# A change to a kernel

A Trainium2 kernel in raw Bass. Each change is traced through the code before it is run; then its result is given, and at the end why.

## The inputs

From the reference program:

~~~python
kernel_name = 'mk_decoder_postln_d2_seqx_r4_aec3b8'
~~~

The reference program's inputs, by name, type and shape:

~~~text
x: float32 [32, 128, 256]
ctx_1024: float32 [32, 128, 256]
mask_BxS2_bk0: bool [32, 128]
L0_attn_a_param: float32 [256]
L0_attn_w_in: float32 [8, 32, 32]
L0_attn_b_in: float32 [8, 32]
L0_attn_w_a: float32 [8, 32, 32]
L0_attn_b_a: float32 [8, 32]
L0_xattn_Wq: float32 [256, 256]
L0_xattn_Wk: float32 [256, 256]
L0_xattn_Wv: float32 [256, 256]
L0_ffn_wg: float32 [256, 8]
L0_ffn_w1: float32 [8, 256, 1024]
L0_ffn_b1: float32 [8, 1024]
L0_ffn_w2: float32 [8, 1024, 256]
L0_ffn_b2: float32 [8, 256]
L1_attn_wq: float32 [256, 2, 128]
L1_attn_wk: float32 [256, 2, 128]
L1_attn_wv: float32 [256, 2, 128]
L1_attn_wo: float32 [2, 128, 256]
L1_xattn_Wq: float32 [256, 256]
L1_xattn_bq: float32 [256]
L1_xattn_Wk: float32 [256, 256]
L1_xattn_bk: float32 [256]
L1_xattn_Wv: float32 [256, 256]
L1_xattn_bv: float32 [256]
L1_xattn_Wo: float32 [256, 256]
L1_xattn_bo: float32 [256]
L1_ffn_hasher_w: float32 [32, 256]
L1_ffn_keys: float32 [64, 32]
L1_ffn_values_down: float32 [64, 256, 32]
L1_ffn_values_up: float32 [64, 32, 256]
L1_ffn_scale: float32 [1]
~~~

## The kernel

This version passes the check below. Parts that the changes do not touch are left out, as marked.

~~~python
from contextlib import ExitStack
import numpy as np
import concourse.bass as bass
from concourse import mybir
F32 = mybir.dt.float32
BF16 = mybir.dt.bfloat16
F32R = mybir.dt.float32r
I32 = mybir.dt.int32
U8 = mybir.dt.uint8
ALU = mybir.AluOpType
ACT = mybir.ActivationFunctionType
AX = mybir.AxisListType.X
P = 128
B, S, D = 32, 128, 256
NC_ = D // P
UB = 2
T = UB * S
# ... lines 18 to 27 left out
NH, HD = 16, 16
# ... lines 29 to 73 left out
    at, parts, where = 0, [], {}
# ... lines 75 to 79 left out
class Arena:
    def __init__(self, nc, start, tile, size):
        self.nc, self.start, self.tile, self.size, self.at = nc, start, tile, size, 0
    def reset(self, at=0):
        self.at = at
    def take(self, shape, rounded=None):
        n = int(np.prod(shape[1:]))
        if rounded:
            self.at = -(-self.at // 8) * 8
        assert self.at + n <= self.size, (self.at + n, self.size)
        self.at += n
        if rounded:
            return self.view(rounded, self.at - n, shape)
        return self.shaped(self.tile[:, self.at - n:self.at], shape)
    def view(self, name, at, shape):
        n = int(np.prod(shape[1:]))
        tile = self.nc.alloc_sbuf_tensor_at(name, [P, n], F32R, offset=self.start + 4 * at)
        return self.shaped(tile[:, :], shape)
# ... lines 98 to 107 left out
        self.fixed = isinstance(i, int)
# ... lines 109 to 116 left out
    def back(self, k):
        return Unit(self.i, self.c - k, self.m)
# ... lines 119 to 131 left out
def done(eng, sem, u, per=1):
    if u.fixed and u.n < 0:
        return
    eng.wait_ge(sem, (u.n + 1) * per)
# ... lines 136 to 143 left out
def decoder(nc, a, where, out):
    ctx = ExitStack()
    with ctx:
# ... lines 147 to 149 left out
        def sem(name):
            in_use.append(nc.alloc_semaphore(name))
            return in_use[-1]
# ... lines 153 to 155 left out
        def bank(k):
            return psum[:, k, :]
# ... lines 158 to 178 left out
        w = {n: arena_w.take([P, NC_, D]) for n in
             ("L0_xattn_Wq", "L0_xattn_Wk", "L0_xattn_Wv", "L1_attn_wq", "L1_attn_wk", "L1_attn_wv",
# ... lines 181 to 198 left out
        ARENA_X, ARENA_Y = 23040, 14464
        arena_x = Arena(nc, -(-nc.sbuf_base // 32) * 32, sb("arena_x", [P, ARENA_X]), ARENA_X)
        arena_y = Arena(nc, -(-nc.sbuf_base // 32) * 32, sb("arena_y", [P, ARENA_Y]), ARENA_Y)
# ... lines 202 to 221 left out
        at = 0
# ... lines 223 to 229 left out
        for g, name in enumerate(("L0_attn_w_in", "L0_attn_w_a")):
# ... lines 231 to 239 left out
        for name in ("L1_attn_wq", "L1_attn_wk", "L1_attn_wv"):
# ... lines 241 to 255 left out
        def add(engine, part):
            phases[engine].append(part)
        def run_layer():
            with nc.Block() as block:
                @block.sync
                def _(eng):
                    for part in phases["sync"]:
                        part(eng)
                @block.tensor
                def _(eng):
                    for part in phases["tensor"]:
                        part(eng)
                @block.scalar
                def _(eng):
                    for part in phases["scalar"]:
                        part(eng)
                @block.vector
                def _(eng):
                    for part in phases["vector"]:
                        part(eng)
                @block.gpsimd
                def _(eng):
                    for part in phases["gpsimd"]:
                        part(eng)
# ... lines 280 to 398 left out
        def chunks(ap):
            return ap.rearrange("p (c t) -> p c t", c=NC_)
# ... lines 401 to 406 left out
        def low_part(dst, src, high):
            return nc.vector.tensor_tensor(dst, src, high.bitcast(F32), ALU.subtract)
        def matmul_split(dst, left, right, start, stop):
            for k, (a_, b_) in enumerate(((0, 0), (0, 1), (1, 0))):
                ins = nc.tensor.matmul(dst, left[a_], right[b_], start=start and k == 0, stop=stop and k == 2,
                                       skip_group_check=True)
            return ins
# ... lines 414 to 427 left out
        arena_y.reset(12800)
        A["r2"] = arena_y.take([P, UB, D])
        A["sc"] = arena_y.take([P, 2, UB, S])
# ... lines 431 to 473 left out
        def a_tensor(pe):
            pe.wait_ge(s_vec, 1)
            pe.wait_ge(s_mask, 1)
            def project(dst, name, src, par=False):
                for m in range(NC_):
                    for c in range(NC_):
                        ws = w[name][:, c, m::2] if par else w[name][:, c, m * P:(m + 1) * P]
                        ins = nc.tensor.matmul(dst[:, m * T:(m + 1) * T], ws, src[:, c, :],
                                               start=(c == 0), stop=(c == NC_ - 1))
                return ins
            def step(t):
# ... lines 485 to 515 left out
                if u4:
# ... lines 517 to 520 left out
                    project(bank(5), "L0_xattn_Wk", A["cF"][:, u4.p], par=True).then_inc(a_k, 1)
# ... lines 522 to 528 left out
                if u4:
                    done(pe, a_x1F, u4)
                    done(pe, a_qp, u4.back(1), 2)
                    project(bank(4), "L0_xattn_Wq", A["x1F"][:, u4.p], par=True).then_inc(a_q, 1)
# ... lines 533 to 572 left out
        def a_scalar(act):
            act.wait_ge(s_setup, N_DECAY)
            act.wait_ge(a_init, 2)
            def step(t):
# ... lines 577 to 608 left out
                if u6:
                    done(act, aT_x2, u6)
                    done(act, a_logit, u6.back(2))
                    nc.scalar.activation(A["x2F"][:, u6.p], chunks(bank(0)), ACT.Copy).then_inc(a_x2F, 1)
                if u3:
                    done(act, aT_x1, u3)
                    done(act, a_q, u3.back(2))
                    nc.scalar.activation(A["x1F"][:, u3.p], chunks(bank(1)), ACT.Copy).then_inc(a_x1F, 1)
                if u6:
                    done(act, a_logit, u6)
                    nc.scalar.activation(logits[:, bass.ds(u6.n * UB, UB), :],
                                         bank(7)[:, 256:256 + UB * E0].rearrange("p (b e) -> p b e", e=E0),
                                         ACT.Copy).then_inc(a_lg, 1)
                if u4:
                    done(act, a_v, u4)
                    done(act, a_ret, u4.back(2))
                    nc.scalar.activation(A["v"][:, u4.p], seqs(bank(6)), ACT.Copy).then_inc(a_vs, 1)
                if u3:
# ... lines 627 to 629 left out
                    nc.scalar.activation(A["cF"][:, u3.p], chunks(bank(3)), ACT.Copy).then_inc(a_cF, 1)
                if u0:
                    done(act, aT_x, u0)
                    done(act, a_r1, u0.back(2))
                    nc.scalar.activation(A["xF"][:, u0.p], chunks(bank(2)), ACT.Copy).then_inc(a_xF, 1)
# ... lines 635 to 773 left out
        arena_y.reset(10240)
        KV["cF"] = arena_y.take([P, 4, NC_, T])
# ... lines 776 to 780 left out
        def r_vector(dve):
# ... lines 782 to 801 left out
            assert k[0] == RV_GAP
# ... lines 803 to 829 left out
            for part in range(R_PARTS):
                at = slice(part * n, (part + 1) * n)
# ... lines 832 to 837 left out
                first = (part * n) % B
# ... lines 839 to 854 left out
            nc.tensor.matmul(bank(0), table("before"), oh, start=True, stop=True)
            nc.tensor.matmul(bank(1), table("ones"), oh, start=True, stop=True).then_inc(r_rank, 1)
        def r_slot_rows(pe, part):
            pe.wait_ge(r_oh, 2 * (part + 1))
            n = KB // R_PARTS
            for k in range(part * n, (part + 1) * n):
                ins = nc.tensor.matmul(bank(6)[:, 0:NB + 1], R["lane_oh"][:, k, :], R["block_id"][:, k, :],
                                       start=(k == 0), stop=(k == KB - 1))
            if part == R_PARTS - 1:
# ... lines 864 to 890 left out
        def kv_scalar(act):
            def step(u):
                done(act, kv_p, u)
                landed4(act, kv_st, u.back(4))
                nc.scalar.activation(KV["kv"][:, u.c % 4, 0], bank(2 + 2 * u.p), ACT.Copy).then_inc(kv_s, 1)
                nc.scalar.activation(KV["kv"][:, u.c % 4, 1], bank(3 + 2 * u.p), ACT.Copy).then_inc(kv_s, 1)
# ... lines 897 to 922 left out
        arena_y.reset()
# ... lines 924 to 930 left out
        M["w"] = arena_y.take([P, 2, 2, WN])
        M["w_high"] = arena_y.view("m_w_high", 0, [P, 2, 2, WN])
        M["w1_low"] = arena_y.take([P, 2, WN], "m_w1_low")
        M["w2_low"] = arena_x.take([P, 2, WN], "m_w2_low")
        M["piece"] = arena_y.take([P, WN // 4], "m_piece")
# ... lines 936 to 1014 left out
        def m_scalar(act):
            def step(t):
# ... lines 1017 to 1033 left out
                if u0:
                    done(act, m_T, u0)
                    done(act, m_hp, u0.back(2), HC)
                    for c in range(NC_):
                        nc.scalar.activation(M["xF"][:, u0.p, 0, c, :], bank(c), ACT.Copy).then_inc(m_xh, 1)
            pipelined(act, TILES, 1, step, unroll=4, peel=4)
        M_BEFORE = 4
        def split_piece(dve, v, which, k):
# ... lines 1042 to 1046 left out
            nc.vector.tensor_copy(M["piece"], M["w"][:, buf, which, at]).then_inc(m_wa, 1)
            dve.wait_ge(m_wa, n + 1)
            low_part(low, M["w"][:, buf, which, at], M["piece"]).then_inc(m_wb, 1)
            dve.wait_ge(m_wb, n + 1)
            nc.vector.tensor_copy(M["w_high"][:, buf, which, at], M["piece"].bitcast(F32)).then_inc(m_ws, 1)
        def m_vector(dve):
            def step(t):
                u = t.at(1, TILES)
                if u:
                    v = u.back(-2)
                    more = not (v.fixed and v.n >= TILES)
                    if u.c % 2 == 0:
                        done(dve, m_hs, u.back(3), HC)
                        nc.vector.tensor_scalar(b1_e[:, (u.c // 2) % 2, :],
                                                vec[:, bass.ds(u.div(2) * HC + V_B1, HC)], 0.0, None,
                                                ALU.add).then_inc(m_b1, 1)
                    for m in range(HC):
                        if m == 0:
                            done(dve, m_yp, u.back(1))
                        dve.wait_ge(m_hh, u.n * HC + (m + 1))
                        low_part(M["h"][:, 1, m, :], M["hr"][:, m % 4, :], M["h"][:, 0, m, :]).then_inc(m_hl, 1)
                        if more and m % 2 == 1:
                            if m == 1:
                                dve.wait_ge(m_w[(v.c // 2) % 2], (v.div(4) + 1) * 32)
                            split_piece(dve, v, u.c % 2, m // 2)
                u0 = t.at(0, TILES)
                if u0:
                    done(dve, m_hp, u0.back(2), HC)
                    for c in range(NC_):
                        dve.wait_ge(m_xh, u0.n * NC_ + (c + 1))
                        low_part(M["xF"][:, u0.p, 1, c, :], bank(c), M["xF"][:, u0.p, 0, c, :]).then_inc(m_xF, 1)
                if u:
                    done(dve, m_yp, u)
                    landed(dve, m_st, u.back(2))
                    for k in range(2):
                        nc.vector.tensor_tensor(M["y"][:, u.p, 2 * k:2 * k + 2, :], seqs(bank(6 + k)),
                                                b2_b[:, bass.ds(u.div(2), 1), :].broadcast_to([P, 2, D]),
                                                ALU.add).then_inc(m_y, 1)
            for k in range(M_BEFORE, 2 * PIECES):
                split_piece(dve, Unit(0, 0), k // PIECES, k % PIECES)
            pipelined(dve, TILES, 1, step, unroll=4, peel=4)
        add("sync", m_sync)
        add("gpsimd", m_gpsimd)
        add("tensor", m_tensor)
        add("scalar", m_scalar)
        add("vector", m_vector)
        def m_end(sp):
            for k in range(2):
                sp.wait_ge(m_st[k], 16 * (TILES // 2))
        add("sync", m_end)
        run_layer()
        arena_y.reset()
        C = {}
        for n in ("x2", "v", "x4"):
# ... lines 1101 to 1107 stand in the diff
        C["t2k"] = arena_y.take([P, H1, T])
        C["e"] = arena_y.take([P, 2, UB * H1, S])
        C["pT"] = arena_y.take([P, UB * H1, S])
        C["oF"] = arena_y.take([P, H1, T])
        C["r"] = arena_y.take([P, UB, D])
        C["r4"] = arena_y.take([P, UB, D])
        C["mx"] = arena_y.take([P, UB * H1])
        C["sum"] = arena_y.take([P, 2, UB * H1])
        C["less"] = arena_y.take([P, UB * H1])
        C["rec"] = arena_y.take([P, UB * H1])
        c_idx_t = sb("c_idx_t", [P, 2, TOP0, UB], I32)
        C_st3, C_st4 = sb("C_st3", [P, UB, 12]), sb("C_st4", [P, UB, 12])
# ... lines 1120 to 1125 stand in the diff
            sem("c_" + n) for n in ("qt", "qr", "kt", "kr", "mx", "sub", "sum", "p", "r4"))
        ln3 = [sem("ln3_" + n) for n in ("st", "ag", "rs", "out")]
        ln4 = [sem("ln4_" + n) for n in ("st", "ag", "rs", "out")]
        c_x3, c_x4 = ln3[3], ln4[3]
        C_LAG = 5
        KV_REST = UNITS - KV_FIRST
        arena_x.reset(9216)
        KV["cF_rest"] = arena_x.take([P, KV_REST, NC_, T])
        arena_x.reset(13312)
        KV["kv_rest"] = arena_x.take([P, 4, 2, NC_ * T])
        kr_in, kr_st = [sem(f"kr_in_{k}") for k in range(KV_REST)], [sem(f"kr_st_{k}") for k in range(4)]
        kr_p, kr_s = sem("kr_p"), sem("kr_s")
        def kv_rest_load(sp, k):
            sp.dma_start(KV["cF_rest"][:, k].rearrange("p c t -> p (c t)"),
                         cF_d[KV_FIRST + k]).then_inc(kr_in[k], 16)
        def kv_rest_tensor(pe):
            for k in range(KV_REST):
                pe.wait_ge(kr_in[k], 16)
                done(pe, kr_s, Unit(0, k - 2), 2)
                project_features(bank(4 + 2 * (k % 2)), "L1_xattn_Wk", KV["cF_rest"][:, k])
                project_rows(bank(5 + 2 * (k % 2)), "L1_xattn_Wv", KV["cF_rest"][:, k]).then_inc(kr_p, 1)
            pe.wait_ge(kr_s, 2 * KV_REST)
        def kv_rest_scalar(act):
            for k in range(KV_REST):
                act.wait_ge(kr_p, k + 1)
                landed4(act, kr_st, Unit(0, k - 4, 4))
                for j in range(2):
                    nc.scalar.activation(KV["kv_rest"][:, k % 4, j], bank(4 + 2 * (k % 2) + j),
                                         ACT.Copy).then_inc(kr_s, 1)
                act.wait_ge(kr_s, 2 * (k + 1))
                act.dma_start(kv_d[KV_FIRST + k], KV["kv_rest"][:, k % 4]).then_inc(kr_st[k % 4], 16)
        def c_sync(sp):
            def step(t):
                if t.fixed and t.n < 2:
                    for k in ((0, 1), range(2, KV_REST))[t.n]:
                        kv_rest_load(sp, k)
                u = t.at(0, UNITS)
                if u:
                    done(sp, c_mix, u.back(2), 2)
                    sp.dma_start(C["x2"][:, u.p], x2_u[u.n]).then_inc(c_in[u.p], 16)
                u = t.at(5, UNITS)
                if u:
                    done(sp, c_x4, u)
                    sp.dma_start(x4_u[u.n], C["x4"][:, u.p]).then_inc(c_st[u.p], 16)
                if t.fixed and t.n == 0:
                    sp.dma_start(X["mask_u8"], a["mask"].rearrange("(a b) s -> a (b s)", a=1)
                                 .broadcast_to([P, B * S])).then_inc(x_mask_in, 16)
                if t.fixed and t.n == UNITS:
                    for k in range(4):
                        sp.wait_ge(kr_st[k], 16 * ((KV_REST + 3 - k) // 4))
                    for k in range(E_EARLY):
                        e_load(sp, Unit(0, k, 4))
            pipelined(sp, UNITS, C_LAG, step, unroll=4)
        def ln_shift(dve, u, stats, sems):
            done(dve, sems[0], u, 2)
            done(dve, sems[2], u.back(1), 2)
            nc.vector.tensor_scalar(stats[:, :, 9:10], stats[:, :, 7:8], LN_EPS, None, ALU.add)
            nc.vector.tensor_scalar(stats[:, :, 10:11], stats[:, :, 6:7], -1.0, None, ALU.mult).then_inc(sems[1], 1)
        def root_and_shift(pool, u, stats, sems):
            done(pool, sems[1], u)
            done(pool, sems[3], u.back(1))
            nc.gpsimd.tensor_tensor(stats[:, :, 8:9], stats[:, :, 9:10], minus_half[:, :, :], ALU.pow).then_inc(sems[2], 1)
            pool.wait_ge(sems[2], u.n * 2 + 1)
            nc.gpsimd.tensor_tensor(stats[:, :, 11:12], stats[:, :, 10:11], stats[:, :, 8:9],
                                    ALU.mult).then_inc(sems[2], 1)
        def ln_result(act, u, src, dst, stats, sems):
            done(act, sems[2], u, 2)
            for b in range(UB):
                ins = nc.scalar.activation(dst[:, b, :], src[:, b, :], ACT.Identity, scale=stats[:, b, 8:9],
                                           bias=stats[:, b, 11:12])
            ins.then_inc(sems[3], 1)
        def c_gpsimd(pool):
            def rope_sum(u, dst, t2, s_t, s_r):
                done(pool, s_t, u)
                nc.gpsimd.tensor_tensor(dst[0:64], dst[0:64], t2[0:64], ALU.add).then_inc(s_r, 1)
            def step(t):
                u, u0, u1, u4 = t.at(0, UNITS), t.at(1, UNITS), t.at(2, UNITS), t.at(5, UNITS)
                if u4:
                    root_and_shift(pool, u4, C_st4, ln4)
                if u:
                    landed(pool, c_y, u.back(2), 4)
                    nc.gpsimd.tensor_copy(c_idx_t[:, u.p], slot_g[:, :, bass.ds(u.n * UB, UB)]).then_inc(c_idx, 1)
                    done(pool, c_idx, u)
                    carry(pool, 2)
                    done(pool, c_mix, u.back(2), 2)
                    carry(pool, 3)
                    for k in range(TOP0):
                        for b in range(UB):
                            nc.gpsimd.indirect_dma_start(
                                out=C["y"][:, u.p, k, b, :], out_offset=None, in_=y_d,
                                in_offset=bass.IndirectOffsetOnAxis(ap=c_idx_t[:, u.p, k, b:b + 1], axis=0),
                                ).then_inc(c_y[u.p], 16)
                if u0:
                    root_and_shift(pool, u0, C_st3, ln3)
                if u1:
                    rope_sum(u1, C["q"][:, u1.p], C["t2q"], c_qt, c_qr)
                    rope_sum(u1, C["k"], C["t2k"], c_kt, c_kr)
                if t.fixed and t.n == UNITS + 3:
                    e_prepare(pool, Unit(0, 0, 4))
            pipelined(pool, UNITS, C_LAG, step, unroll=4)
        def heads(ap):
            return ap.rearrange("p (n s) -> p n s", s=S)
        def c_tensor(pe):
            kv_rest_tensor(pe)
            def project(u, k, name, s_out, read):
                for r in read:
# ... lines 1232 to 1245 stand in the diff
                    done(pe, c_pTs, u3.back(1))
                    for n in range(UB * H1):
# ... lines 1248 to 1255 stand in the diff
                    done(pe, c_q2, u2)
                    done(pe, c_k2, u2)
                    done(pe, c_ex, u2.back(1))
                    nc.tensor.matmul(bank(4), ident_bf[:, :],
                                     causal_bf[:, None, :].broadcast_to([P, UB * H1, S]), start=True, stop=False,
                                     skip_group_check=True)
                    for b in range(UB):
                        for h in range(H1):
                            n = b * H1 + h
                            ins = nc.tensor.matmul(bank(4)[:, n * S:(n + 1) * S],
                                                   C["q"][:, u2.p, h, b * S:(b + 1) * S],
                                                   C["k"][:, h, b * S:(b + 1) * S], start=False,
                                                   stop=(n == UB * H1 - 1), skip_group_check=True)
                    ins.then_inc(c_S, 1)
# ... lines 1270 to 1276 stand in the diff
                    done(pe, c_os, u3.back(1))
                    for b in range(UB):
                        for h in range(H1):
                            ins = nc.tensor.matmul(bank(6)[:, h * T + b * S:h * T + (b + 1) * S],
                                                   C["v"][:, u3.p, b, h * P:(h + 1) * P],
                                                   C["pT"][:, b * H1 + h, :], start=True, stop=True)
                    ins.then_inc(c_o, 1)
                if u1:
# ... lines 1285 to 1292 stand in the diff
                    done(pe, c_os, u3)
                    for b in range(UB):
                        for h in range(H1):
                            ins = nc.tensor.matmul(bank(7)[:, b * D:(b + 1) * D], C["oF"][:, h, b * S:(b + 1) * S],
                                                   w["L1_attn_wo"][:, h, :], start=(h == 0), stop=(h == H1 - 1))
                    ins.then_inc(c_wo, 1)
                if t.fixed and t.n == UNITS + 2:
                    e_query(pe, Unit(0, 0, 4), 1)
            pipelined(pe, UNITS, C_LAG, step, unroll=4)
        def c_scalar(act):
            kv_rest_scalar(act)
            def step(t):
                u0, u1, u2, u3, u4 = (t.at(k, UNITS) for k in (1, 2, 3, 4, 5))
# ... lines 1306 to 1312 stand in the diff
                    nc.scalar.activation(C["pT"], heads(bank(5)), ACT.Copy).then_inc(c_pTs, 1)
                if u4:
                    landed(act, c_st, u4.back(2))
                    ln_result(act, u4, C["r4"], C["x4"][:, u4.p], C_st4, ln4)
                if u1:
                    done(act, c_q, u1)
                    done(act, c_S, u1.back(2))
                    nc.scalar.activation(C["q"][64:P, u1.p], bank(1)[64:P, :].rearrange("p (h t) -> p h t", h=H1),
                                         ACT.Copy).then_inc(c_q2, 1)
                if u3:
                    done(act, c_o, u3)
                    done(act, c_wo, u3.back(1))
                    nc.scalar.activation(C["oF"], chunks(bank(6)), ACT.Copy).then_inc(c_os, 1)
                if u2:
                    done(act, c_sub, u2)
                    done(act, c_pT, u2.back(2))
                    done(act, c_sum, u2.back(2))
                    for n in range(UB * H1):
                        ins = nc.scalar.activation(C["e"][:, u2.p, n, :], heads(bank(4))[:, n, :], ACT.Exp,
                                                   scale=1.0 / P, bias=C["less"][:, n:n + 1],
                                                   accum_out=C["sum"][:, u2.p, n:n + 1])
                    ins.then_inc(c_ex, 1)
                if t.fixed and t.n == UNITS + 2:
                    e_take_turned(act, Unit(0, 0, 4), 0)
                if u1:
                    done(act, c_k, u1)
                    done(act, c_S, u1.back(1))
                    nc.scalar.activation(C["k"][64:P], bank(2)[64:P, :].rearrange("p (h t) -> p h t", h=H1),
                                         ACT.Copy).then_inc(c_k2, 1)
                if u0:
                    done(act, c_r4, u0.back(4))
                    ln_result(act, u0, C["r"], C["x3"][:, u0.c % 4], C_st3, ln3)
                if u2:
                    done(act, c_sum, u2)
                    for n in range(UB * H1):
                        ins = nc.scalar.activation(C["e"][:, u2.p, n, :], C["e"][:, u2.p, n, :], ACT.Copy,
                                                   scale=C["rec"][:, n:n + 1])
                    ins.then_inc(c_p, 1)
                if u1:
                    done(act, c_v, u1)
                    done(act, c_o, u1.back(2))
                    nc.scalar.activation(C["v"][:, u1.p], seqs(bank(3)), ACT.Copy).then_inc(c_vs, 1)
                if t.fixed and t.n == UNITS + 2:
                    e_take_query(act, Unit(0, 0, 4), 1)
                if t.fixed and t.n == UNITS + 3:
                    e_keys(act, Unit(0, 0, 4))
            pipelined(act, UNITS, C_LAG, step, unroll=4)
        def c_vector(dve):
            def rope_products(src, dst, t2, s_t):
                s3 = heads(src)
                d3, t3 = heads(dst.rearrange("p h t -> p (h t)")), heads(t2.rearrange("p h t -> p (h t)"))
                def tb(name, lo, hi):
                    return table(name)[lo:hi, None, :].broadcast_to([hi - lo, UB * H1, S])
# ... lines 1366 to 1371 stand in the diff
                        C["r"][:, b, :], C["y"][:, u.p, k, b, :], gates[:, k, bass.ds(u.n * UB + b, 1)],
                        C["x2"][:, u.p, b, :] if k == 0 else C["r"][:, b, :], ALU.mult, ALU.add)
                ins.then_inc(c_mix, 1)
            def step(t):
                u0, u1, u2, u4 = (t.at(k, UNITS) for k in (1, 2, 3, 5))
                if u4:
                    done(dve, c_wo, u4)
                    done(dve, c_x4, u4.back(1))
                    nc.vector.tensor_tensor(C["r4"], seqs(bank(7)), C["x3"][:, u4.c % 4], ALU.add).then_inc(c_r4, 1)
                    done(dve, c_r4, u4)
# ... lines 1382 to 1387 stand in the diff
                    done(dve, c_x3, u0.back(1))
                    mix(u0, 0)
                    dve.wait_ge(c_mix, u0.n * 2 + 1)
                    mix(u0, 1)
                    dve.wait_ge(c_mix, u0.n * 2 + 2)
                    ln_bn(dve, u0, C["r"], C_st3, ln3)
                    ln_moments(dve, u0, C_st3, ln3, cell=1)
                    ln_shift(dve, u0, C_st3, ln3)
                if u1:
                    done(dve, c_q, u1)
                    done(dve, c_S, u1.back(2))
                    done(dve, c_qr, u1.back(1))
                    rope_products(bank(1), C["q"][:, u1.p], C["t2q"], c_qt)
                if u2:
                    done(dve, c_S, u2)
                    nc.vector.tensor_reduce(C["mx"], heads(bank(4)), AX, ALU.max, negate=True).then_inc(c_mx, 1)
                    done(dve, c_mx, u2)
                    done(dve, c_ex, u2.back(1))
                    nc.vector.tensor_scalar(C["less"], C["mx"], 1.0 / P, None, ALU.mult).then_inc(c_sub, 1)
                if u1:
                    done(dve, c_k, u1)
                    done(dve, c_S, u1.back(1))
                    done(dve, c_kr, u1.back(1))
                    rope_products(bank(2), C["k"], C["t2k"], c_kt)
                if u2:
                    done(dve, c_ex, u2)
                    done(dve, c_p, u2.back(1))
                    nc.vector.reciprocal(C["rec"], C["sum"][:, u2.p]).then_inc(c_sum, 1)
                if t.fixed and t.n == UNITS + 2:
                    for k in range(4):
                        dve.wait_ge(kr_st[k], 16 * ((KV_REST + 3 - k) // 4))
                    e_constants(dve)
            pipelined(dve, UNITS, C_LAG, step, unroll=4)
        add("sync", c_sync)
        add("gpsimd", c_gpsimd)
        add("tensor", c_tensor)
        add("scalar", c_scalar)
        add("vector", c_vector)
        arena_x.reset()
        VW = 2 * HD
        X = {}
        X["x4"] = arena_x.take([P, 2, UB, D])
        X["kv"] = arena_x.take([P, 2, 2, NC_ * T])
        X["x4F"] = arena_x.take([P, NC_, T])
        X["mask_u8"] = arena_x.take([P, B * S // 4]).bitcast(U8)
        X["q"] = arena_x.take([P, 2, NC_, T])
        X["k"] = arena_x.take([P, 2, 2, NC_ * T])
        X["mask"] = arena_x.take([P, T]).bitcast(BF16).rearrange("p (u t) -> p u t", u=2)
        X["mask_key"] = arena_x.take([P, 2, UB])
        X["mx"] = arena_x.take([P, 2, P])
        X["mT"] = arena_x.take([P, 2, P], "x_less_max")
# ... lines 1439 to 1444 stand in the diff
        X["r"] = arena_x.take([P, UB, D])
        X["rec"] = arena_x.take([P, NC_, S])
        X["half"] = arena_x.take([P, 2, VW])
        x_mask_in, x_mask, x_mkey = sem("x_mask_in"), sem("x_mask"), sem("x_mkey")
        X_st = sb("X_st", [P, UB, 10])
        x_in, x_st = sem2("x_in"), sem2("x_st")
        x_xT, x_q, x_S, x_mxT, x_less, x_pv, x_wo = (
            sem("x_" + n) for n in ("xT", "q", "S", "mxT", "less", "pv", "wo"))
        x_xF, x_qs, x_ks, x_ex, x_mT = (
            sem("x_" + n) for n in ("xF", "qs", "ks", "ex", "mT"))
        x_vs, x_mx, x_rec, x_at, x_r, x_xb, x_one = (
            sem("x_" + n) for n in ("vs", "mx", "rec", "at", "r", "xb", "one"))
        ln5 = [sem("ln5_" + n) for n in ("st", "ag", "rs", "out")]
        x_x5 = ln5[3]
        E_LAG, E_TAIL = 4, 2
        def seq_done(eng, s, u, b, per=1, k=None):
            if u.fixed and u.n < 0:
                return
            if b < 0:
                u, b = u.back(1), b + 2
                if u.fixed and u.n < 0:
                    return
            eng.wait_ge(s, u.n * (2 * per) + (b * per + (per if k is None else k)))
        E_EARLY = 2
        def e_load(sp, u):
            done(sp, x_xb, u.back(2))
            done(sp, x_xT, u.back(2))
            landed(sp, c_st, u)
            sp.dma_start(X["x4"][:, u.p], x4_u[u.n]).then_inc(x_in[u.p], 16)
            done(sp, x_ks, u.back(2), 4)
            done(sp, x_vs, u.back(2))
            sp.dma_start(X["kv"][:, u.p], kv_d[u.n]).then_inc(x_in[u.p], 16)
        def e_store(sp, u):
            done(sp, x_x5, u)
            sp.dma_start(x5_u[u.n], X["x5"][:, u.p]).then_inc(x_st[u.p], 16)
        def e_sync(sp):
            def step(t):
                u = t.at(0, UNITS)
                if u and not (u.fixed and u.n < E_EARLY):
                    e_load(sp, u)
                if t.fixed and t.n == 1:
                    for k in range(2):
                        sp.wait_ge(c_st[k], 16 * per_parity)
                    d_weights(sp)
                u = t.at(4, UNITS)
                if u:
                    e_store(sp, u)
                if t.fixed and t.n == UNITS - 1:
                    d_load(sp, Unit(0, 0, 4))
                    d_load(sp, Unit(0, 1, 4))
            pipelined(sp, UNITS, E_LAG, step, unroll=4, peel=4, tail=E_TAIL)
            e_store(sp, Unit(0, UNITS - 2, 4))
            for part, per in ((x_ks, 4), (x_vs, 1), (x_q, 1), (x_mask, 1), (x_xb, 1)):
                sp.wait_ge(part, UNITS * per)
# ... lines 1499 to 1534 left out
        def e_take_turned(act, u, k):
            done(act, x_xT, u)
            done(act, x_q, u.back(1))
            nc.scalar.activation(X["x4F"], chunks(bank(k)), ACT.Copy).then_inc(x_xF, 1)
# ... lines 1539 to 1544 left out
        def e_keys(act, u):
            landed(act, x_in, u, 2)
            seq_done(act, x_less, u.back(2), 1, 2)
            for par, name in enumerate(("even_heads", "odd_heads")):
# ... lines 1549 to 1556 left out
        D0, D1 = Unit(0, 0, 4), Unit(0, 1, 4)
        def e_tensor(pe):
            for part in (c_os, c_ex, c_pTs):
                pe.wait_ge(part, UNITS)
            pe.wait_ge(x_one, 6)
            def scores(u, b):
                seq_done(pe, x_mT, u, b - 1)
                for quad in range(4):
                    row = slice(32 * quad, 32 * quad + 1)
                    nc.tensor.matmul(bank(quad), mask_one[row, :],
                                     X["mask"][row, u.p, None, b * S:(b + 1) * S].broadcast_to([1, 4, S]),
                                     start=True, stop=False, skip_group_check=True)
                for c in range(NC_):
                    for quad in range(4):
                        rows = slice(32 * quad, 32 * quad + 32)
                        ins = nc.tensor.matmul(bank(quad)[:, c * 2 * S:(c + 1) * 2 * S],
                                               X["q"][rows, u.p, c, b * S:(b + 1) * S],
                                               X["k"][rows, u.p, :, c * T + b * S:c * T + (b + 1) * S],
                                               start=False, stop=(c == 1), skip_group_check=True)
                ins.then_inc(x_S, 1)
            def turn_max(u, b):
                seq_done(pe, x_mx, u, b)
                nc.tensor.transpose(bank(0)[:, 0:P], X["mx"][:, b, :], ident).then_inc(x_mxT, 1)
            def keys_first(u, b, half):
                seq_done(pe, x_mT, u, b)
                seq_done(pe, x_ex, u, b, 2, 1) if half else seq_done(pe, x_ex, u, b - 1, 2)
                for j in range(4):
                    for quad in (2 * half, 2 * half + 1):
                        rows = slice(32 * quad, 32 * quad + 32)
                        nc.tensor.matmul(bank(4 + quad % 2)[:, j * S:(j + 1) * S], X["pick"][rows, j, :],
                                         X["mT"][rows, b, :], start=(j == 0), stop=False, skip_group_check=True)
                for j in range(4):
                    c, par = divmod(j, 2)
                    for quad in (2 * half, 2 * half + 1):
                        rows = slice(32 * quad, 32 * quad + 32)
                        ins = nc.tensor.matmul(bank(4 + quad % 2)[:, j * S:(j + 1) * S],
                                               X["k"][rows, u.p, par, c * T + b * S:c * T + (b + 1) * S],
                                               X["q"][rows, u.p, c, b * S:(b + 1) * S],
                                               start=False, stop=(j == 3), skip_group_check=True)
                ins.then_inc(x_less, 1)
            def values(u, b):
                seq_done(pe, x_ex, u, b, 2)
                seq_done(pe, x_at, u, b - 1)
                for c in range(NC_):
                    for par in range(2):
                        for kind in range(2):
                            for quad in range(4):
                                at = (4 * quad + 2 * c + par) * S
                                left = (X["v"][:, u.p, b, 8 * c + 2 * quad + par, :], X["half"][:, par, :])[kind]
                                ins = nc.tensor.matmul(
                                    bank(7)[32 * quad:32 * quad + 32, (kind * NC_ + c) * S:(kind * NC_ + c + 1) * S],
                                    left, X["eT"][:, b, at:at + S],
                                    start=(c == par == kind == 0), stop=(c == par == kind == 1), skip_group_check=True)
                ins.then_inc(x_pv, 1)
# ... lines 1611 to 1617 stand in the diff
                    done(pe, x_ks, u1, 4)
                    done(pe, x_mask, u1)
                    scores(u1, 0)
                if u3:
                    if u1:
                        done(pe, x_qs, u1)
                    else:
                        done(pe, d_hF, D0)
                    e_output(pe, u3)
                if u2:
                    keys_first(u2, 1, 0)
                    if not u1:
                        seq_done(pe, x_mx, u2, 1)
                        d_similar(pe, D0)
                    done(pe, x_vs, u2)
                    values(u2, 0)
                if u1:
                    turn_max(u1, 0)
                if u2 and not u1:
                    seq_done(pe, x_mT, u2, 1)
                    d_turn(pe, D1, 0)
                if u2:
                    keys_first(u2, 1, 1)
                if u2 and not u1:
                    d_hash(pe, D1, 1)
                if u1:
                    scores(u1, 1)
                if u0 and not (u0.fixed and u0.n == 0):
                    done(pe, x_r, u0.back(3))
                    done(pe, x_qs, u0.back(1))
                    e_turn(pe, u0, 6)
                if u1 and not u0:
                    done(pe, x_r, u3)
                    done(pe, x_qs, u1)
                    d_turn(pe, D0, 6)
                if u1:
                    keys_first(u1, 0, 0)
                if u2:
                    values(u2, 1)
                if u2 and not u1:
                    d_weights_turn(pe, D0)
                    d_similar(pe, D1)
                if u1:
                    turn_max(u1, 1)
                if u0 and not (u0.fixed and u0.n == 0):
                    e_query(pe, u0, 6)
                if u1 and not u0:
                    d_hash(pe, D0, 6)
                if u1:
                    keys_first(u1, 0, 1)
            pipelined(pe, UNITS, E_LAG, step, unroll=4, peel=4, tail=E_TAIL)
        def e_scalar(act):
            def exps(u, b, half):
# ... lines 1671 to 1675 left out
            def less_rows(u, b):
                seq_done(act, x_mxT, u, b)
                seq_done(act, x_less, u.back(1), b, 2)
                nc.scalar.activation(X["mT"][:, b, :], bank(0)[:, 0:P], ACT.Copy).then_inc(x_mT, 1)
# ... lines 1680 to 1802 left out
        arena_y.reset()
# ... lines 1804 to 1806 left out
        K["v"] = arena_y.take([P, 2, VN])
        K["v_high"] = arena_y.view("d_v_high", 0, [P, 2, VN])
        K["vd_low"] = arena_y.take([P, VN], "d_vd_low")
        K["piece"] = arena_y.take([P, VN // SL], "d_piece")
        K["th"] = arena_y.take([P, 2, 2, T])
# ... lines 1812 to 1828 left out
        assert arena_x.at <= 4608
        arena_x.reset(4608)
        K["gP"] = arena_x.take([P, 4, 2, 2 * T], "d_g_parts")
        assert arena_x.at <= 4608 + 4356
# ... lines 1833 to 1853 left out
        def d_split(dve, which, k):
# ... lines 1855 to 1860 left out
            low_part((K["vd_low"], K["vu_low"])[which][:, at], K["v"][:, which, at], K["piece"]).then_inc(d_vb, 1)
# ... lines 1862 to 1938 left out
        def d_tensor(pe):
# ... lines 1940 to 1942 left out
            def up(u, s):
# ... lines 1944 to 1948 left out
                for k in range(2):
                    for b in range(UB):
                        at = k * T + b * S
                        ins = matmul_split(bank(6 + u.p)[:, b * D:(b + 1) * D],
                                           [K["gP"][:, s % 4, part, at:at + S] for part in range(2)],
# ... lines 1954 to 1956 left out
            def step(t):
                u0, u1, u2, u3 = (t.at(k, UNITS) for k in range(4))
                for s in range(SL):
                    if u2:
# ... lines 1961 to 1965 left out
                        for k in range(2):
                            j = 2 * s + k
                            for c in range(NC_):
                                ins = matmul_split(bank(2 + s % 4)[:, k * T:(k + 1) * T],
                                                   [x[:, c, j * P:(j + 1) * P] for x in down],
                                                   [K["x5P"][:, u2.p, part, c, :] for part in range(2)],
# ... lines 1972 to 1990 left out
        def d_take_turned(act, u, k):
# ... lines 1992 to 1994 left out
            nc.scalar.activation(K["x5F"][:, u.p], chunks(bank(k)), ACT.Copy).then_inc(d_xF, 1)
        def d_take_hash(act, u, k):
            done(act, d_h, u)
            done(act, d_sim, u.back(1))
            nc.scalar.activation(K["hF"], bank(k)[0:PD, 0:T], ACT.Copy).then_inc(d_hF, 1)
        def d_take_similar(act, u):
            done(act, d_sim, u)
            done(act, d_top, u.back(1), N_TOP)
            nc.scalar.activation(K["sim"], bank(1)[:, T:T + UB * NE1].rearrange("p (b e) -> p b e", b=UB),
                                 ACT.Copy).then_inc(d_sims, 1)
# ... lines 2005 to 2007 left out
        def d_high_x5(act, u):
            done(act, d_xF, u)
            slice_done(act, d_z, u.back(2), SL - 1)
            nc.scalar.activation(K["x5P"][:, u.p, 0], K["x5F"][:, u.p], ACT.Copy).then_inc(d_xh, 1)
        def d_take_weights(act, u):
            done(act, d_wTp, u)
            done(act, d_wst, u.back(1), 32)
            nc.scalar.activation(K["wT"], bank(1)[:, T + S:T + 2 * S], ACT.Copy).then_inc(d_wT, 1)
        def d_scalar(act):
            def high(u, s):
                slice_done(act, d_g, u, s)
                slice_done(act, d_up, u, s - 4)
                nc.scalar.activation(K["gP"][:, s % 4, 0], K["g"][:, s % 2], ACT.Copy).then_inc(d_gh, 1)
# ... lines 2021 to 2046 left out
        def choose(dve, u, part):
            steps = [0, 5, 9][part:part + 1]
# ... lines 2049 to 2055 left out
            if part == 0:
# ... lines 2057 to 2070 left out
            if part == 1:
# ... lines 2072 to 2082 left out
            if part == 2:
# ... lines 2084 to 2095 left out
            assert steps[0] == (5, 9, N_TOP)[part], steps
        def d_low_x5(dve, u):
            done(dve, d_xh, u)
            low_part(K["x5P"][:, u.p, 1], K["x5F"][:, u.p], K["x5P"][:, u.p, 0]).then_inc(d_xl, 1)
# ... lines 2100 to 2160 left out
~~~

## The check

Each version is built for the chip and then run in the instruction-level simulator with its race detector on. The run must end, and the outputs must be finite and agree with the reference within bounds. A version can fail by a data race, a semaphore race, a deadlock, NaN or inf, wrong values, a read of memory that it has not written, or a refusal by the build. The simulator fills memory that was never written with NaN and refuses most reads of bytes that still belong to an earlier tile. The race detector takes semaphore waits and drains, with what follows from them, as order. Queue order serves between TensorE's matmuls and transposes, except in the row-tile case below; on another engine it does not order a compute instruction's write after an earlier compute instruction's read, whatever the distance. It also counts as data races, when nothing orders them, two engines on one PSUM bank and 32-partition quadrant, reads included; two matmuls from different row tiles of one tiling mode into one bank and quadrant; and two Pool instructions in which different Q7 cores both read or both write the same 16 partitions, the cores being counted from each operand's start partition. A wait on an engine's compute instruction covers its earlier compute instructions. Most reads of SBUF or PSUM bytes last written under another tensor's name are refused, padding included.

## Change 1, to the kernel above

~~~diff
--- before.py
+++ after.py
@@ -1101,7 +1101,7 @@
             C[n] = arena_y.take([P, 2, UB, D])
         C["x3"] = arena_y.take([P, 4, UB, D])
         C["y"] = arena_y.take([P, 2, TOP0, UB, D])
-        C["x3F"] = arena_y.take([P, NC_, T])
+        C["x3P"] = arena_y.take([P, 2, NC_, T], "c_x3_parts")
         C["q"] = arena_y.take([P, 2, H1, T])
         C["k"] = arena_y.take([P, H1, T])
         C["t2q"] = arena_y.take([P, H1, T])
@@ -1120,6 +1120,7 @@
         c_in, c_y, c_st = sem2("c_in"), sem2("c_y"), sem2("c_st")
         c_idx, c_mix, c_x3T, c_q, c_k, c_v, c_S, c_pT, c_o, c_wo = (
             sem("c_" + n) for n in ("idx", "mix", "x3T", "q", "k", "v", "S", "pT", "o", "wo"))
+        c_x3l, c_wh, c_wl = sem("c_x3l"), sem("c_wh"), sem("c_wl")
         c_x3F, c_q2, c_k2, c_vs, c_ex, c_pTs, c_os = (
             sem("c_" + n) for n in ("x3F", "q2", "k2", "vs", "ex", "pTs", "os"))
         c_qt, c_qr, c_kt, c_kr, c_mx, c_sub, c_sum, c_p, c_r4 = (
@@ -1232,14 +1233,15 @@
                     done(pe, r, u.back(1))
                 for h in range(H1):
                     for c in range(NC_):
-                        ins = nc.tensor.matmul(bank(k)[:, h * T:(h + 1) * T], w[name][:, c, h * P:(h + 1) * P],
-                                               C["x3F"][:, c, :], start=(c == 0), stop=(c == NC_ - 1))
+                        ins = matmul_split(bank(k)[:, h * T:(h + 1) * T],
+                                           [C["w"][:, name, part, c, h * P:(h + 1) * P] for part in range(2)],
+                                           [C["x3P"][:, part, c, :] for part in range(2)], c == 0, c == NC_ - 1)
                 ins.then_inc(s_out, 1)
             def step(t):
                 u1, u2, u3 = (t.at(k, UNITS) for k in (2, 3, 4))
                 if u1:
                     done(pe, c_x3, u1)
-                    done(pe, c_x3F, u1.back(1))
+                    done(pe, c_x3l, u1.back(1))
                     to_feature(bank(0), C["x3"][:, u1.c % 4]).then_inc(c_x3T, 1)
                 if u3:
                     done(pe, c_p, u3)
@@ -1248,8 +1250,10 @@
                         ins = nc.tensor.transpose(bank(5)[:, n * S:(n + 1) * S], C["e"][:, u3.p, n, :], ident)
                     ins.then_inc(c_pT, 1)
                 if u1:
-                    done(pe, c_x3F, u1)
-                    project(u1, 1, "L1_attn_wq", c_q, (c_qt, c_q2))
+                    if t.fixed and t.n == 2:
+                        pe.wait_ge(c_wl, 3)
+                    done(pe, c_x3l, u1)
+                    project(u1, 1, 0, c_q, (c_qt, c_q2))
                 if u2:
                     done(pe, c_qr, u2)
                     done(pe, c_kr, u2)
@@ -1270,7 +1274,7 @@
                 if t.fixed and t.n == UNITS + 2:
                     e_turn(pe, Unit(0, 0, 4), 0)
                 if u1:
-                    project(u1, 2, "L1_attn_wk", c_k, (c_kt, c_k2))
+                    project(u1, 2, 1, c_k, (c_kt, c_k2))
                 if u3:
                     done(pe, c_pTs, u3)
                     done(pe, c_vs, u3)
@@ -1285,8 +1289,10 @@
                     done(pe, c_vs, u1.back(1))
                     for b in range(UB):
                         for c in range(NC_):
-                            ins = nc.tensor.matmul(bank(3)[:, b * D:(b + 1) * D], C["x3F"][:, c, b * S:(b + 1) * S],
-                                                   w["L1_attn_wv"][:, c, :], start=(c == 0), stop=(c == NC_ - 1))
+                            ins = matmul_split(bank(3)[:, b * D:(b + 1) * D],
+                                               [C["x3P"][:, part, c, b * S:(b + 1) * S] for part in range(2)],
+                                               [C["w"][:, 2, part, c, :] for part in range(2)], b == c == 0,
+                                               c == NC_ - 1)
                     ins.then_inc(c_v, 1)
                 if u3:
                     done(pe, c_r4, u3.back(1))
@@ -1306,7 +1312,7 @@
                 if u1:
                     done(act, c_x3T, u1)
                     done(act, c_v, u1.back(1))
-                    nc.scalar.activation(C["x3F"], chunks(bank(0)), ACT.Copy).then_inc(c_x3F, 1)
+                    nc.scalar.activation(C["x3P"][:, 0], chunks(bank(0)), ACT.Copy).then_inc(c_x3F, 1)
                 if u3:
                     done(act, c_pT, u3)
                     done(act, c_o, u3.back(1))
@@ -1366,6 +1372,11 @@
                 nc.vector.tensor_tensor(d3[0:64], s3[0:64], tb("rope_cos", 0, 64), ALU.mult)
                 nc.vector.tensor_tensor(t3[0:32], s3[32:64], tb("rope_sin", 32, 64), ALU.mult)
                 nc.vector.tensor_tensor(t3[32:64], s3[0:32], tb("rope_sin", 0, 32), ALU.mult).then_inc(s_t, 1)
+            for k, name in enumerate(("L1_attn_wq", "L1_attn_wk", "L1_attn_wv")):
+                nc.vector.tensor_copy(C["w"][:, k, 0], w[name][:, :, :]).then_inc(c_wh, 1)
+            for k, name in enumerate(("L1_attn_wq", "L1_attn_wk", "L1_attn_wv")):
+                dve.wait_ge(c_wh, k + 1)
+                low_part(C["w"][:, k, 1], w[name][:, :, :], C["w"][:, k, 0]).then_inc(c_wl, 1)
             def mix(u, k):
                 for b in range(UB):
                     ins = nc.vector.scalar_tensor_tensor(
@@ -1382,6 +1393,10 @@
                     ln_bn(dve, u4, C["r4"], C_st4, ln4)
                     ln_moments(dve, u4, C_st4, ln4)
                     ln_shift(dve, u4, C_st4, ln4)
+                if u1:
+                    done(dve, c_x3F, u1)
+                    done(dve, c_v, u1.back(1))
+                    low_part(C["x3P"][:, 1], chunks(bank(0)), C["x3P"][:, 0]).then_inc(c_x3l, 1)
                 if u0:
                     landed(dve, c_in, u0)
                     landed(dve, c_y, u0, 4)
@@ -1439,6 +1454,7 @@
         X["pick"] = arena_x.take([P, 4, P], "x_pick")
         X["xb"] = arena_x.take([P, 4, UB, D])
         X["v"] = arena_x.take([P, 2, UB, NH, VW])
+        C["w"] = arena_x.view("c_w_parts", ARENA_X - 3 * 2 * NC_ * D, [P, 3, 2, NC_, D])
         X["eT"] = arena_x.take([P, 2, NH * S])
         X["aF"] = arena_x.take([P, NC_, T])
         X["x5"] = arena_x.take([P, 2, UB, D])
@@ -1611,7 +1627,7 @@
             def step(t):
                 u0, u1, u2, u3 = (t.at(k, UNITS) for k in range(4))
                 if t.fixed and t.n == 1:
-                    for part in (c_x3F, c_qr, c_kr, c_q2, c_k2, c_vs, c_r4):
+                    for part in (c_x3l, c_qr, c_kr, c_q2, c_k2, c_vs, c_r4):
                         pe.wait_ge(part, UNITS)
                 if u1:
                     done(pe, x_qs, u1)
~~~

### Trace

**Step 1, the hunks.**
- Arena Y: `C["x3F"]` (512 words) becomes `C["x3P"]`, [P, 2, NC_, T], an F32R view named `c_x3_parts`.
- Semaphores: `c_x3l`, `c_wh` and `c_wl` are new.
- `project` uses `matmul_split` with `C["w"]` and `C["x3P"]` into banks 1 and 2.
- PE waits: `c_x3F` becomes `c_x3l` before `to_feature` into bank 0 and before the first projection. At fixed tick 2 there is also `pe.wait_ge(c_wl, 3)`.
- The K projection is passed index 1. The V projection is split into bank 3 with `start` only for `b == c == 0`.
- ACT writes `x3P[:, 0]` from bank 0.
- DVE startup: three copies and three low parts into `C["w"]`.
- DVE step: a new low part reads bank 0 and writes `x3P[:, 1]`.
- Arena X: `C["w"]` is a view at `ARENA_X - 3 * 2 * NC_ * D`.
- `e_tensor` waits on `c_x3l` for UNITS.

**Step 2, space in arena Y.** The banks hold 512 columns and T is 256, so H1 is 2. `mix` is called with k 0 and 1, so TOP0 is 2.
- x2, v and x4: 3 × 1024 = 3072. x3: 2048, giving 5120. y: 2048, giving 7168.
- 7168 is a multiple of 8, so `x3P` adds no padding: 1024, giving 8192.
- q 1024, k 512, t2q 512 and t2k 512 give 10752. e 1024, pT 512, oF 512, r 512 and r4 512 give 13824.
- mx 4, sum 8, less 4 and rec 4 give 13844 words, or 55376 bytes.

The arena has 14464 words, or 57856 bytes. It fits by 2480 bytes.

**Step 3, does the arena X view overlap anything live?** The view starts at 23040 − 3072 = 19968 and ends at exactly 23040. `view` has no assertion, so the live ranges are added by hand.
- `cF_rest` starts at 9216 and `kv_rest` covers 13312 to 17408.
- X: x4 1024, kv 3072, x4F 3584, mask_u8 4608, q 5632, k 7680, mask 7936, mask_key 7940, mx 8196.
- mT starts at 8200 and ends at 8456. pick ends at 8968, xb at 11016, v at 13064, eT at 17160, aF at 17672, x5 at 18696, r at 19208, rec at 19464, half at 19528.

19528 is below 19968, so 440 words lie between. `K["gP"]` sits at 4608 to 8704, also clear. Earlier phases end with their own `run_layer` block.

**Step 4, is `C["w"]` bound when used?** It is assigned after `add("vector", c_vector)`, but `add` only appends. The functions run in a later `run_layer()`, after the X section, because the C phase has none before it. Five dimensions are already used by `C["y"]` with `take`, which goes through the same `shaped`. `C["w"][:, k, 0]` and `w[name][:, :, :]` are both [P, 2, 256].

**Step 5, who writes the weight parts before the first read?** DVE copies three high parts, each incrementing `c_wh`. Each low part waits `c_wh` at k + 1, so the same-engine read after write has a semaphore. `c_wl` reaches 3. PE first projects at tick 2, since u1 is `t.at(2, UNITS)`. Is tick 2 fixed? `pipelined` is left out. The lag is 5, so u4 is absent at ticks 0 to 4, and these ticks are a prologue distinct from the loop body. The guard therefore fires before the first `project`. Later ticks follow it in PE order. The original `w` was read by PE in this block with no load wait in `c_tensor`, so its load belongs to an earlier block.

**Step 6, bank 0 and `x3P` across units.** First trip, u1.n = 0: PE transposes (`c_x3T` = 1), and ACT waits it and writes the high part (`c_x3F` = 1). DVE waits `done(dve, c_x3F, u1)`, reads bank 0 and the high part, and writes the low part (`c_x3l` = 1). PE waits for 1 and projects.

Next unit, n = 1:
- PE waits `c_x3l` ≥ 1 before writing bank 0, which covers DVE's read and, through `c_x3F`, ACT's.
- ACT waits `c_v` ≥ 1 before overwriting the high part. PE had waited `c_x3l` ≥ 1 before those matmuls, so DVE's read of the old high part is covered too.
- DVE waits `c_v` ≥ 1 before overwriting the low part.

Middle trip, n = 7: the thresholds are 7 for the previous unit and 8 for this one, in the same pattern. ACT and DVE never read the bank together. At the tail, `e_turn(pe, Unit(0, 0, 4), 0)` writes bank 0 at tick UNITS + 2. The last u1 is at tick UNITS + 1, where PE already waited for the last `c_x3l`.

**Step 7, can the new DVE wait close a cycle?** At tick t, DVE waits for `c_x3F` from ACT's first block of tick t.
- That needs `c_x3T`, PE's first work of tick t, and `c_v` from PE at tick t − 1.
- PE's transpose needs `c_x3` from ACT at tick t − 1 and `c_x3l` from DVE at tick t − 1.
- ACT's `ln_result` for u0 at t − 1 needs DVE's `mix` and moments of t − 1, and ACT's earlier exps need `c_sub` of t − 1.
- PE's work before `c_v` at t − 1 needs ACT's `c_pTs`, `c_q2` and `c_k2` of older units, and `c_p` from the tick before.

DVE's u4 block before the new part needs `c_wo`, which PE produced as u3 at t − 1. Nothing reaches DVE work behind the new wait in tick t. The edges run backwards in ticks or forwards in one tick's order.

**Step 8, accumulation bits.** In `project`, each h starts with c = 0 and k = 0. The h = 1 start clears the whole bank's bits, but h = 0 is complete and its data stays. In bank 3 only b = c = 0 sets `start`. For b = 1 the columns 256 to 511 still have clear bits, so the first product overwrites and later ones add, as the Trainium skill's PSUM page states. Stale bits from unit n − 1 are cleared by the next start.

**Step 9, operands and values.** ACT Copy and DVE copy write F32R destinations. `low_part` subtracts the high bits seen as F32 and writes F32R. The products are high·high, high·low and low·high, with the operands in the right order for Q and K (weights left) and V (activations left). The dropped term is low·low, which is tiny. DVE's subtraction has one PSUM input and one SBUF input, which is legal. No GpSimd operand touches PSUM.

**Step 10, phase ends.** `e_tensor` waits `c_x3l` for UNITS, reached once per unit. K tensors laid over arena Y start with `d_weights`, after all `c_st`. The last x4 follows `c_wo`, which PE issues after all `c_v`, so the enlarged `x3P` is free. Three more semaphores are allocated. The total is left out, so no sum can be formed.

**Step 11, weighing.** No fault was found. The riskiest new access is DVE's second read of bank 0. It is closed by `done(dve, c_x3F, u1)` on one side and `done(pe, c_x3l, u1.back(1))` on the other. Residual risk lies in the unseen `pipelined` and the semaphore count. The forecast is that the version passes.

Verdict before the run: it passes the check (chance of passing: 83 in 100).

### Result

The version passed the check.

## Why change 1 passed

A near version failed with a data race:

~~~text
RaceCondition: Single-core race (core 0)
WRITE(arena_x) without proper synchronization with prior op READ(c_w_parts_6472) which is DVE instruction #906, but this WRITE is only synchronized with DVE instructions through #902.
Prior Instruction I-16104 : DVE TensorTensor wait:S[c_wh]>=1 out=[dt.float32r@c_w_parts_6472_set+512:[[3072, 128], [1, 512]]] in=[dt.float32@arena_w_set+4984:[[10104, 128], [1, 512]], dt.float32@c_w_parts_6472_set:[[3072, 128], [1, 512]]] op=AluOpType.subtract  update:S[c_wl]++1
[cut]
~~~

From that version to this one:

~~~diff
--- before.py
+++ after.py
@@ -1455,6 +1455,5 @@
         X["xb"] = arena_x.take([P, 4, UB, D])
         X["v"] = arena_x.take([P, 2, UB, NH, VW])
-        assert 3 * 2 * NC_ * D <= 2 * NH * S
-        C["w"] = arena_x.view("c_w_parts", -(-arena_x.at // 8) * 8, [P, 3, 2, NC_, D])
+        C["w"] = arena_x.view("c_w_parts", ARENA_X - 3 * 2 * NC_ * D, [P, 3, 2, NC_, D])
         X["eT"] = arena_x.take([P, 2, NH * S])
         X["aF"] = arena_x.take([P, NC_, T])
~~~

The risky part is the address of `C["w"]`. `C["w"]` is used in the same phase as `kv_rest`, which `arena_x.reset(13312)` puts at words 13312 to 17408. DVE fills the weight parts at the start of `c_vector` and PE reads them all phase, while ACT's `kv_rest_scalar` writes `kv_rest` with no wait on DVE.

The passing line `ARENA_X - 3 * 2 * NC_ * D` gives 19968 to 23040, above `kv_rest` and above the X tensors' end at 19528, so no ordering against those is needed.

The near version used `-(-arena_x.at // 8) * 8`, which is 13064, giving 13064 to 16136. Its assert compared the size only with `eT` (3072 against 4096). The read in the message, `c_w_parts_6472_set`, 512 words, is then 13064 to 13576 and shares 13312 to 13576 with `kv_rest`. The WRITE(arena_x) was ordered only through DVE #902, before read #906. The writer is cut from the message; likely it is the first `kv_rest` activation.

The deciding rule is in the check: unordered accesses to the same bytes, at least one of them a write, are a data race. The overlap comes from the code. Whether the passing version runs correctly on a chip is not run.

The trace in hindsight. The forecast was right. Step 3 decided it: it set 19968 against both `kv_rest` (to 17408) and the X tensors (to 19528), and both ends recount correctly. The arena Y total in step 2, 13844 of 14464 words, also recounts. Step 5 rests on the left-out `pipelined` for a fixed tick 2, but needs it little: DVE increments `c_x3l` after all of `c_wl`, so PE's `c_x3l` wait covers the weight parts too. Step 11 names bank 0 as the riskiest access, while the near version failed on placement. The pass settles the semaphore count and the build doubts, but nothing about the chip.

To carry over. When a view is placed at a chosen offset in a shared arena, compare its range with every tensor live in the phase that uses it, including those taken after an earlier `reset`, as well as its neighbours in the list where it is declared.
